# A change to a kernel

A Trainium2 kernel in raw Bass. Each change is traced through the code before it is run; then its result is given, and at the end why.

## The inputs

The reference program's inputs, by name, type and shape:

~~~text
x: float32 [2, 256, 256]
ctx_1024: float32 [2, 4096, 256]
mask_1x1xSxS2_if1: int32 [1, 1, 256, 4096]
mask_SxS2_ff0: float32 [256, 4096]
L0_xattn_Wq: float32 [256, 256]
L0_xattn_bq: float32 [256]
L0_xattn_Wk: float32 [256, 256]
L0_xattn_bk: float32 [256]
L0_xattn_Wv: float32 [256, 256]
L0_xattn_bv: float32 [256]
L0_xattn_Wo: float32 [256, 256]
L0_xattn_bo: float32 [256]
L0_attn_norm_w: float32 [256]
L0_attn_in_w: float32 [1024, 256]
L0_attn_in_b: float32 [1024]
L0_attn_dwa_k: float32 [512, 1, 4]
L0_attn_dwa_b: float32 [512]
L0_attn_A: float32 [512, 16]
L0_attn_Bm: float32 [16, 512]
L0_attn_sym_k: float32 [512, 1, 9]
L0_attn_sym_b: float32 [512]
L0_attn_pw_w: float32 [512, 512]
L0_attn_pw_b: float32 [512]
L0_attn_ha_w: float32 [256, 512]
L0_attn_ha_b: float32 [256]
L0_attn_hb_w: float32 [256, 512]
L0_attn_hb_b: float32 [256]
L0_attn_fuse_w: float32 [512, 512]
L0_attn_fuse_b: float32 [512]
L0_attn_out_w: float32 [256, 512]
L0_attn_out_b: float32 [256]
L0_ffn_ln1_g: float32 [256]
L0_ffn_ln1_b: float32 [256]
L0_ffn_w1: float32 [1024, 256]
L0_ffn_b1: float32 [1024]
L0_ffn_ln2_g: float32 [1024]
L0_ffn_ln2_b: float32 [1024]
L0_ffn_w2: float32 [256, 1024]
L0_ffn_b2: float32 [256]
L1_xattn_Wq: float32 [256, 256]
L1_xattn_bq: float32 [256]
L1_xattn_Wk: float32 [256, 256]
L1_xattn_bk: float32 [256]
L1_xattn_Wv: float32 [256, 256]
L1_xattn_bv: float32 [256]
L1_attn_Wq: float32 [256, 1024]
L1_attn_Wk: float32 [256, 1024]
L1_attn_Wv: float32 [256, 1024]
L1_attn_Wo: float32 [1024, 256]
L1_ffn_expert_embeddings: float32 [8, 256]
L1_ffn_first_linear: float32 [8, 512, 256]
L1_ffn_second_linear: float32 [8, 256, 512]
~~~

## The kernel

This version passes the check below. Parts that the changes do not touch are left out, as marked.

~~~python
import itertools
from contextlib import ExitStack
import numpy as np
import concourse.bass as bass
from concourse import mybir
F32 = mybir.dt.float32
BF16 = mybir.dt.bfloat16
I32 = mybir.dt.int32
ALU = mybir.AluOpType
ACT = mybir.ActivationFunctionType
AX = mybir.AxisListType
P = 128
B, S, S2, D = 2, 256, 4096, 256
T = B * S
TT = T // P
CT = D // P
H, DH = 16, 16
G = 4
# ... lines 19 to 21 left out
CH = 512
NCH = S2 // CH
ROWS = 6 * DH
KROWS = ROWS + 3
# ... lines 26 to 28 left out
Q_PARTS = (0, 1, 2, 0, 1, 0)
# ... lines 30 to 41 left out
COLS = {"bq": 2, "bk": 2, "in_b": 8, "dwa_b": 4, "sym_b": 4, "pw_b": 4, "ha_b": 2, "hb_b": 2,
        "fuse_b": 4, "norm_w": 2, "dwa_k": 16, "sym_k": 36, "bq1": 2, "bk1": 2}
ROW_NAMES = {"bo": 256, "out_b": 256, "g1": 256, "b1": 256, "w1b": 1024, "g2": 1024, "b2": 1024,
             "w2b": 256, "bv": 256, "bv1": 256}
GROUPS = B * (H // 4)
QUARTERS = 4
# ... lines 48 to 56 stand in the diff
    for name, n in sizes.items():
        out[name] = at
        at += n
    return out, at
COL_AT, N_COLS = offsets(COLS)
# ... lines 62 to 67 stand in the diff
    for c in range(NCH + LAG):
        for i in range(2):
            if c < NCH:
                keys[0, c, i] = next(turn)
            if c >= LAG:
                values[0, c - LAG, i] = next(turn)
    for pair in range(2):
        tops[0, pair] = next(turn)
    for gg in range(GROUPS):
# ... lines 77 to 101 left out
def build(nc, t):
    ctx = ExitStack()
    with ctx:
        arena = ctx.enter_context(nc.sbuf_tensor("arena", [P, 53120], F32))
        psum = ctx.enter_context(nc.psum_tensor("psum", [P, 8, 512], F32))
        def sem(name):
            return ctx.enter_context(nc.semaphore(name))
        def f32(at, n):
            return arena[:, at:at + n]
        def b16(at, n):
            return arena[:, at:at + n // 2].bitcast(BF16)
        KST = [b16(8192 * i, 16384).rearrange("p (j n) -> p j n", j=G) for i in range(2)]
        CTX = [f32(16384 + 1024 * i, 1024).rearrange("p (c n) -> p c n", c=CT) for i in range(SLOTS)]
        K32 = [f32(22528 + 512 * i, 512) for i in range(3)]
# ... lines 116 to 118 left out
        MASKB = b16(33296, 8192).rearrange("p (t n) -> p t n", t=2)
        QST = b16(37392, 8192).rearrange("p (h n) -> p h n", h=H)
        PR = [f32(41488 + 1024 * i, 1024) for i in range(4)]
        KPT = [b16(45584 + 768 * i, 1536).rearrange("p (r n) -> p r n", r=3) for i in range(3)]
        CTXS = f32(47888, 256)
        X = f32(48144, 1024).rearrange("p (t c) -> p t c", t=TT)
        PVS = f32(49168, 256)
        CTXN = f32(49424, 1024).rearrange("p (t c) -> p t c", t=TT)
        at = 50448
        IDENT = f32(at, 128); at += 128
        IDENTB = b16(at, 128); at += 64
        COLT = f32(at, N_COLS); at += N_COLS
        BV = f32(at, 256); at += 256
        MX = [f32(at + 32 * i, 32) for i in range(2)]; at += 64
        ONESB2 = b16(at, 2); at += 1
        M8 = f32(at, 8); at += 8
        MR = f32(at, 8); at += 8
        MPART = b16(at, 24).rearrange("p (m r) -> p m r", r=3); at += 12
        RINV = f32(at, 8).rearrange("p (t j) -> p t j", t=2); at += 8
        BN = f32(at, 48); at += 48
# ... lines 139 to 150 stand in the diff
        WV = f32(52608, 512).rearrange("p (c f) -> p c f", c=CT)
        def col(name, i):
            return COLT[:, COL_AT[name] + i:COL_AT[name] + i + 1]
# ... lines 154 to 191 left out
        UH = f32(26624, 4096).rearrange("p (t f) -> p t f", t=TT)
# ... lines 193 to 215 left out
        PM = [f32(at, 512).rearrange("p (t n) -> p t n", t=2) for at in (40960, 41472, 46096, 46608)]
# ... lines 217 to 243 left out
        at = 52096
# ... lines 245 to 252 left out
        ESUM = f32(at, 4); at += 4
# ... lines 254 to 256 left out
        FSUM = f32(at, 64); at += 64
# ... lines 258 to 264 left out
        kparts = nc.dram_tensor("kparts", [B, 3, D, S2], BF16, kind="Internal").ap()
        qparts = nc.dram_tensor("qparts", [3, D, T], BF16, kind="Internal").ap()
# ... lines 267 to 276 stand in the diff
        ln_var = sem("ln_var")
        ln_sd = sem("ln_sd")
        h_ready = sem("h_ready")
        ht_psum = sem("ht_psum")
# ... lines 281 to 287 stand in the diff
        k_split = sem("k_split")
        k_low = sem("k_low")
        k_stored = [sem(f"k_stored{i}") for i in range(3)]
        k_stacked = [[sem(f"k_stacked{i}_{q}") for q in range(QUARTERS)] for i in range(2)]
        ring_filled = sem("ring_filled")
        ring_drained = sem("ring_drained")
        s_ready = sem("s_ready")
        s_maxed = sem("s_maxed")
        m_step = sem("m_step")
        pv_done = sem("pv_done")
        pv_copied = sem("pv_copied")
# ... lines 299 to 305 stand in the diff
            b_out x_ready
            c_padded c_in c_in_copied c_a_weights c_conv_b c_sigmoid c_silu c_a c_a_copied
# ... lines 308 to 317 left out
        on = {name: sem(name) for name in SIGNALS}
        def by_part_of(ap):
# ... lines 320 to 326 stand in the diff
            return t["ctxT"][b].rearrange("(c p) n -> p c n", p=P)[:, :, c * CH:(c + 1) * CH]
        @block.sync
# ... lines 329 to 346 stand in the diff
                b, g = gg // GPB, gg % GPB
# ... lines 348 to 396 stand in the diff
                first_values_done(c + 2)
                load_ctx(1, c, 0)
            for gg in range(GROUPS - 2):
# ... lines 400 to 417 left out
            def load(dst, src, name):
                sp.dma_start(dst, src).then_inc(on[name], 16)
# ... lines 420 to 428 left out
            load(WO, by_part("woT"), "rows_loaded")
            load(WOUT, by_part("woutT"), "rows_loaded")
            load(ROWS_T, t["rows"][:, 0:N_FFN_ROWS].broadcast_to((P, N_FFN_ROWS)), "rows_loaded")
            sp.wait_ge(on["w_quantised"], 6)
            for dst, name in ((WHA, "whaT"), (WHB, "whbT"), (WFU, "wfuT")):
                load(dst, by_part(name), "mix_loaded")
# ... lines 435 to 441 stand in the diff
            sp.wait_ge(on["c_habm"], 1)
            load(CONST, t["consts"], "const_loaded")
            sp.wait_ge(on["c_fuse"], 4)
            load(CTXK[0], t["ctx"][0].rearrange("(k p) c -> p k c", p=P), "ctxk_loaded0")
            sp.wait_ge(on["c_out"], 4)
            def load_mask(n):
                unit, half = n // 2, n % 2
# ... lines 449 to 476 left out
            sp.dma_start(t["out"].rearrange("(t p) c -> p t c", p=P), X).then_inc(out_stored, 16)
            sp.wait_ge(out_stored, 16)
        @block.gpsimd
        def _(pool):
            nc.gpsimd.memset(IDENT, 0.0).then_inc(built, 1)
            nc.gpsimd.memset(IDENTB, 0.0).then_inc(built, 1)
            nc.gpsimd.memset(ONES, 1.0).then_inc(built, 1)
            nc.gpsimd.memset(ONESB2, 1.0).then_inc(built, 1)
            pool.wait_ge(built, 4)
            for m in (IDENT, IDENTB):
                nc.gpsimd.affine_select(out=m, in_=m, compare_op=ALU.not_equal, fill=1.0, base=0,
# ... lines 488 to 497 stand in the diff
            pool.wait_ge(on["c_padded"], 2)
            nc.gpsimd.memset(AWK, 0.0).then_inc(on["c_a_weights"], 1)
            nc.gpsimd.memset(ABIAS, 0.0).then_inc(on["c_a_weights"], 1)
            pool.wait_ge(on["c_a_weights"], 2)
            pool.wait_ge(on["bm_loaded"], 48)
# ... lines 503 to 509 left out
            for piece in range(16):
                pool.wait_ge(on["f_rope_part"], 3 * (piece + 1))
                i, half = piece % 8 // 2, piece % 2
# ... lines 513 to 520 left out
        def _(act):
            def load_ctx(c):
                act.dma_start(CTX[c], ctx_chunk(0, c)).then_inc(ctx_loaded[c], 16)
            def load_mask(i):
# ... lines 525 to 544 stand in the diff
                if r >= 3:
                    act.wait_ge(k_stored[r % 3], 16 * (r // 3))
                bias = COLT[:, COL_AT["bk"] + f:COL_AT["bk"] + f + 1]
                nc.scalar.activation(KPT[r % 3][:, 0, :], ring_bank(slot), ACT.Identity, bias=bias).then_inc(k_copied, 1)
                nc.scalar.activation(K32[r % 3], ring_bank(slot), ACT.Identity, bias=bias).then_inc(ring_drained, 1)
            def copy_values(b, c, i):
                slot, kc = VALUE_AT[b, c, i], 4 * c + 2 * i
                act.wait_ge(ring_filled, slot + 1)
                nc.scalar.activation(V[:, kc:kc + 2, :, 0:DH],
                                     ring_bank(slot).rearrange("p (o h d) -> p o h d", o=2, h=H),
                                     ACT.Copy).then_inc(ring_drained, 1)
            def copy_tops(gg):
                for pair in range(2):
                    slot, b, j = TOP_AT[gg, pair], gg // GPB, G * (gg % GPB) + 2 * pair
                    act.wait_ge(ring_filled, slot + 1)
                    nc.scalar.activation(QST[ROWS:KROWS, j:j + 2, b * S:(b + 1) * S],
                                         ring_heads(slot)[ROWS:KROWS], ACT.Copy).then_inc(ring_drained, 1)
            def exps(step):
                for pair in range(2):
                    slot = EXP_AT[step, pair]
                    act.wait_ge(ring_filled, slot + 1)
                    if pair == 0 and step >= 4:
                        act.wait_ge(pv_done, step - 3)
                    nc.scalar.activation(PR[step % 4][:, pair * CH:(pair + 1) * CH], ring_bank(slot), ACT.Exp)\
                      .then_inc(ring_drained, 1)
            def copy_weighed(gg):
# ... lines 571 to 573 left out
                nc.scalar.activation(PVS, PV, ACT.Copy).then_inc(pv_copied, 1)
            def copy_context(gg):
                slot = CONTEXT_AT[gg]
                act.wait_ge(ring_filled, slot + 1)
# ... lines 578 to 590 stand in the diff
                    if m == KC // 2 - 1 and gg + 1 < GROUPS:
                        copy_tops(gg + 1)
# ... lines 593 to 605 left out
            def root():
                sqrts[0] += 1
                act.wait_ge(ln_var, sqrts[0])
                nc.scalar.activation(SD[:, 0:4], SD[:, 4:8], ACT.Sqrt).then_inc(ln_sd, 1)
            turns = [1]
            def copy_turned(dst, scale=None):
                for c in range(CT):
                    act.wait_ge(ht_psum, CT * turns[0] + c + 1)
                    if scale is None:
                        nc.scalar.activation(dst[:, c, :], psum[:, 6 + c, :], ACT.Copy).then_inc(ht_ready, 1)
                    else:
                        nc.scalar.activation(dst[:, c, :], psum[:, 6 + c, :], ACT.Identity,
                                             scale=col(scale, c)).then_inc(ht_ready, 1)
# ... lines 619 to 670 left out
            for n in range(8):
                act.wait_ge(on["d_hidden"], n + 1)
                part = UH[:, n // 2, n % 2 * 512:(n % 2 + 1) * 512]
# ... lines 674 to 694 left out
            for w in range(4):
                act.wait_ge(on["e_bias"], w + 1)
                signal(nc.scalar.activation(PE1[w % 2], PE1[w % 2], ACT.Exp, bias=ENB[:, w:w + 1],
                                            accum_out=ESUM[:, w:w + 1]), "e_exp")
# ... lines 699 to 711 left out
            def head_exps(n):
# ... lines 713 to 716 left out
                for qt in range(2):
                    seen = keys(n, qt)
                    signal(nc.scalar.activation(PM[n % 4][:, qt, 0:seen], src[:, qt, 0:seen], ACT.Exp, scale=DM ** -0.5,
                                                bias=FNB[:, 2 * n + qt:2 * n + qt + 1],
                                                accum_out=FSUM[:, 2 * n + qt:2 * n + qt + 1]), "f_exp")
# ... lines 722 to 751 left out
        def _(dve):
            dve.wait_ge(x_loaded, 16)
            for i in range(TT):
                nc.vector.bn_stats(BN[:, 6 * i:6 * i + 6], X[:, i, :]).then_inc(ln_step, 1)
# ... lines 756 to 760 left out
            nc.vector.tensor_scalar(SD[:, 4:8], mean[:, :, 1], 1e-5, None, ALU.add).then_inc(ln_var, 1)
            dve.wait_ge(ln_sd, 1)
            nc.vector.reciprocal(SD[:, 4:8], SD[:, 0:4]).then_inc(ln_step, 1)
            dve.wait_ge(ln_step, 2 * TT + 1)
# ... lines 765 to 792 stand in the diff
                if half == 0:
                    dve.wait_ge(mask_loaded[qt], 32)
                at = slice(half * 2 * CH, (half + 1) * 2 * CH)
                nc.vector.tensor_scalar(MASKB[:, qt, at], MASKI[:, qt, at], 0.0, MASKED, ALU.is_equal, ALU.mult)\
                  .then_inc(mask_step, 1)
            def row_tops(n):
                g, i = divmod(n, UNITS)
                col = QUARTERS * (i % 8) + i // 8
                dve.wait_ge(s_ready, n + 1)
                nc.vector.tensor_reduce(MX[g % 2][:, col:col + 1], unit_banks(n).rearrange("p b n -> p (b n)"),
                                        AX.X, ALU.max).then_inc(s_maxed, 1)
            def split_max(g):
                n = 5 * g
                dve.wait_ge(s_maxed, UNITS * (g + 1))
# ... lines 807 to 813 left out
                nc.vector.scalar_tensor_tensor(out=MR, in0=M8, scalar=-1.0, in1=MPART[:, :, 0],
                                               op0=ALU.mult, op1=ALU.subtract).then_inc(m_step, 1)
                dve.wait_ge(m_step, n + 3)
                nc.vector.tensor_copy(MPART[:, :, 1], MR).then_inc(m_step, 1)
                dve.wait_ge(m_step, n + 4)
                nc.vector.tensor_tensor(MPART[:, :, 2], MR, MPART[:, :, 1], ALU.subtract).then_inc(m_step, 1)
# ... lines 820 to 825 stand in the diff
                dve.wait_ge(norm_step, n + 1)
                out = CTXN[:, 2 * b:2 * b + 2, G * DH * g:G * DH * (g + 1)].rearrange("p t (j d) -> p t j d", j=G)
                nc.vector.tensor_tensor(out, turned[:, :, :, 0:DH],
                                        RINV.unsqueeze(3).broadcast_to((P, 2, G, DH)), ALU.mult)\
                  .then_inc(norm_step, 1)
                dve.wait_ge(norm_step, n + 2)
                flat = CTXN[:, 2 * b:2 * b + 2, G * DH * g:G * DH * (g + 1)]
                bv = BV[:, G * DH * g:G * DH * (g + 1)].unsqueeze(1).broadcast_to((P, 2, G * DH))
                nc.vector.tensor_tensor(flat, flat, bv, ALU.add).then_inc(norm_step, 1)
# ... lines 835 to 840 left out
            def quantise_weights():
                dve.wait_ge(on["raw_loaded"], 32)
# ... lines 843 to 851 left out
                for n, (w, tw) in enumerate(((W1RAW, TW1), (W2RAW, TW2))):
# ... lines 853 to 855 left out
                    dve.wait_ge(signal, 3 * n + 1)
                    nc.vector.tensor_scalar(w, w, ROUND, 1.0, ALU.subtract, ALU.min).then_inc(signal, 1)
# ... lines 858 to 873 stand in the diff
                for i in range(2):
                    if c < NCH:
# ... lines 876 to 878 left out
                    for _ in range(UNITS_AT[c] // 2 - (c < NCH)):
                        row_tops(n)
                        if n == UNITS - 1:
# ... lines 882 to 889 stand in the diff
                gg, k = divmod(step, KC)
                if k == 5 and gg:
                    normalise(gg - 1)
                if k % 2 == 1 and step >= 3:
                    before = divmod(step // 2 - 1, KC // 2)
# ... lines 895 to 900 left out
            def root():
                roots[0] += 1
                dve.wait_ge(ln_sd, roots[0])
                mark(nc.vector.reciprocal(SD[:, 4:8], SD[:, 0:4]))
                done()
            def deviation(factor=1.0, eps=1e-5):
# ... lines 907 to 910 left out
                ins.then_inc(ln_var, 1)
# ... lines 912 to 933 left out
            for i in range(TT):
                centred(HS, X, i).then_inc(h_ready, 1)
            dve.wait_ge(h_ready, 2 * TT)
# ... lines 937 to 993 left out
            dve.wait_ge(on["rows_loaded"], 48)
# ... lines 995 to 1009 left out
            for n in range(8):
                i, half = n // 2, n % 2
# ... lines 1012 to 1043 left out
            for i in range(TT):
                centred(HLE, X, i).then_inc(h_ready, 1)
# ... lines 1046 to 1048 left out
            def mask_scores(w):
                for n in range(8):
                    half = n // 4
                    if n % 4 == 0:
                        dve.wait_ge(on[f"mask1_loaded{half}"], 16 * (w + 1))
# ... lines 1054 to 1066 left out
                nc.vector.tensor_tensor(ENB[:, one], CQ[:, one], ET[:, one], ALU.subtract).then_inc(on["e_bias"], 1)
# ... lines 1068 to 1088 left out
            for i in range(TT):
                centred(HLE, X, i).then_inc(h_ready, 1)
# ... lines 1091 to 1093 left out
            for piece in range(16):
                which, i, half = piece // 8, piece % 8 // 2, piece % 2
# ... lines 1096 to 1104 left out
                part = on["f_rope_part"]
                nc.vector.tensor_tensor(T2[piece % 2][:, :, 0:DM // 2], src[:, :, DM // 2:DM], lo, ALU.mult)\
                  .then_inc(part, 1)
                nc.vector.tensor_tensor(T2[piece % 2][:, :, DM // 2:DM], src[:, :, 0:DM // 2], hi, ALU.mult)\
                  .then_inc(part, 1)
                nc.vector.tensor_tensor(out, src, c, ALU.mult).then_inc(part, 1)
# ... lines 1111 to 1128 left out
            def scale_exps(n):
# ... lines 1130 to 1132 left out
                for qt in range(2):
                    part = PM[n % 4][:, qt, 0:keys(n, qt)]
# ... lines 1135 to 1156 left out
            for i in range(TT):
                centred(HLE, X, i).then_inc(h_ready, 1)
# ... lines 1159 to 1181 left out
            nc.vector.tensor_tensor(gap, best2, best1, ALU.subtract).then_inc(on["g_logits"], 1)
# ... lines 1183 to 1208 left out
            for i in range(TT):
                dve.wait_ge(on["g_sel"], i + 1)
                nc.vector.tensor_tensor(SELW[:, i], SEL[:, i],
                                        weights[:, i, :].unsqueeze(2).broadcast_to((P, E, CAP)), ALU.mult)\
# ... lines 1213 to 1215 left out
                nc.vector.tensor_copy(SELT[:, k, :], psum[:, [0, 1, 0, 1][k], :]).then_inc(on["g_selt_copied"], 1)
            for i in range(TT):
                dve.wait_ge(on["g_out"], i + 1)
# ... lines 1219 to 1239 stand in the diff
            def project_keys(b, c, f):
                slot, n = KEY_AT[b, c, f], load_number(b, c, 0)
                pe.wait_ge(ctx_loaded[n % SLOTS], 16 * (n // SLOTS + 1))
                ring_free(slot)
                for k in range(CT):
                    last = nc.tensor.matmul(ring_bank(slot), WK[:, k, f * P:(f + 1) * P], CTX[n % SLOTS][:, k, :],
                                            start=(k == 0), stop=(k == CT - 1))
                last.then_inc(ring_filled, 1)
            def project_values(b, c, i):
                slot, n = VALUE_AT[b, c, i], load_number(b, c, b)
                pe.wait_ge(ctx_loaded[n % SLOTS], 16 * (n // SLOTS + 1))
# ... lines 1251 to 1257 left out
            def scores(n, masked):
                g, i = divmod(n, UNITS)
                quarter, j, qt, b = i // 8, i % 8 // 2, i % 2, g // GPB
                if n >= 2:
                    pe.wait_ge(s_maxed, n - 1)
                if i % 8 == 0:
                    pe.wait_ge(k_stacked[g % 2][quarter], 96 * (g // 2 + 1))
                q = QST[0:ROWS, G * (g % GPB) + j, b * S + qt * P:b * S + (qt + 1) * P]
                for half in range(2):
                    at = slice((2 * quarter + half) * CH, (2 * quarter + half + 1) * CH)
                    out = unit_banks(n)[:, half, :]
                    last = nc.tensor.matmul(out, q, KST[g % 2][0:ROWS, j, at], start=True, stop=not masked,
                                            skip_group_check=True)
                    if masked:
                        last = nc.tensor.matmul(out, IDENTB, MASKB[:, qt, at], start=False, stop=True,
                                                skip_group_check=True)
                last.then_inc(s_ready, 1)
# ... lines 1275 to 1284 left out
            def turned_scores(step, masked):
                gg, kc = divmod(step, KC)
                b, g = divmod(gg, GPB)
                if kc == 0:
                    pe.wait_ge(ring_drained, TOP_AT[gg, 1] + 1)
                    pe.wait_ge(kones_loaded[gg % 2], 16)
# ... lines 1291 to 1305 left out
            def weigh_values(step):
# ... lines 1307 to 1309 left out
                pe.wait_ge(ring_drained, EXP_AT[step, 1] + 1)
# ... lines 1311 to 1316 left out
            def turn_context(gg):
# ... lines 1318 to 1320 left out
                for qt in range(2):
                    last = nc.tensor.transpose(ring_bank(slot)[:, qt * P:(qt + 1) * P], PVS[:, qt * P:(qt + 1) * P],
                                               IDENT)
                last.then_inc(ring_filled, 1)
# ... lines 1325 to 1331 stand in the diff
                            scores(n, masked)
                            n += 1
                        project_values(0, c - LAG, i)
                        for _ in range(UNITS_AT[c] // 2 - (c < NCH)):
                            scores(n, masked)
                            n += 1
                turn_max(0)
                for gg in range(GROUPS):
                    for m in range(KC // 2):
                        if m == KC // 2 - 1 and gg + 1 < GROUPS:
# ... lines 1342 to 1349 stand in the diff
                            turn_context(gg - 1)
                        if gg or m:
# ... lines 1352 to 1355 left out
                        if gg + 1 == GROUPS and m == KC // 4:
                            pe.wait_ge(on["w_summed"], 2)
                            pe.wait_ge(s_maxed, GROUPS * UNITS)
                            nc.tensor.matmul(psum[:, 0, 0:2], ONES, WSUM, start=True, stop=True)\
                              .then_inc(on["w_total"], 1)
# ... lines 1361 to 1380 stand in the diff
                attend(True)
            with pe.Else():
                attend(False)
            turns = [1]
            def turn(src, need, sem_=None):
                pe.wait_ge(ht_ready, CT * turns[0])
                for c in range(CT):
# ... lines 1388 to 1392 left out
                    last.then_inc(ht_psum, 1)
                turns[0] += 1
            def turned():
                pe.wait_ge(ht_ready, CT * turns[0])
# ... lines 1397 to 1413 left out
            pe.wait_ge(on["rows_loaded"], 48)
# ... lines 1415 to 1421 left out
            pe.wait_ge(on["mix_loaded"], 80)
            pe.wait_ge(on["bm_loaded"], 48)
# ... lines 1424 to 1490 left out
            for n in range(8):
                i, half = n // 2, n % 2
# ... lines 1493 to 1503 left out
            for i in range(TT):
                pe.wait_ge(on["d_turned2_copied"], i + 1)
# ... lines 1506 to 1512 stand in the diff
                linear(psum[:, f, :], WQ1, hs, f, "e_q")
            pe.wait_ge(on["e_q_copied"], CT)
# ... lines 1515 to 1557 left out
            for w in range(4):
                if w < 3:
# ... lines 1560 to 1566 stand in the diff
            turn(AO, 0)
            turned()
            for i in range(TT):
                linear_rows(psum[:, i, 0:256], tok(HTE, i), WV1, True, "e_out")
            turn(HLE, 3 * TT, h_ready)
            turned()
            pe.wait_ge(on["qkv_loaded"], 64)
            def project(which, first_wait):
                for n in range(8):
                    i, half = n // 2, n % 2
# ... lines 1577 to 1697 left out
            for k in range(4):
                pe.wait_ge(on["g_selt_copied"], 4)
                for m in range(IT):
                    for e in (2 * k, 2 * k + 1):
                        half = e % 2
# ... lines 1703 to 1726 left out
def layout(inputs):
# ... lines 1728 to 1735 left out
    rows = {"bo": a["L0_xattn_bo"], "out_b": a["L0_attn_out_b"], "g1": a["L0_ffn_ln1_g"],
# ... lines 1737 to 1768 left out
~~~

## The check

Each version is built for the chip and then run in the instruction-level simulator with its race detector on. The run must end, and the outputs must be finite and agree with the reference within bounds. A version can fail by a data race, a semaphore race, a deadlock, NaN or inf, wrong values, a read of memory that it has not written, or a refusal by the build. The simulator fills memory that was never written with NaN and refuses most reads of bytes that still belong to an earlier tile. The race detector takes semaphore waits and drains, with what follows from them, as order. Queue order serves between TensorE's matmuls and transposes, except in the row-tile case below; on another engine it does not order a compute instruction's write after an earlier compute instruction's read, whatever the distance. It also counts as data races, when nothing orders them, two engines on one PSUM bank and 32-partition quadrant, reads included; two matmuls from different row tiles of one tiling mode into one bank and quadrant; and two Pool instructions in which different Q7 cores both read or both write the same 16 partitions, the cores being counted from each operand's start partition. A wait on an engine's compute instruction covers its earlier compute instructions. Most reads of SBUF or PSUM bytes last written under another tensor's name are refused, padding included.

## Change 1, to the kernel above

~~~diff
--- before.py
+++ after.py
@@ -48,9 +48,11 @@
 UNITS = 8 * QUARTERS
 RING = 3
 SLOTS = 6
-LAG = 4
+LAG = 3
+BRANCH = 4
 AHEAD = 6
-UNITS_AT = {5: 6, 6: 6, 7: 6, 8: 6, 9: 4, 10: 4, 11: 6}
+RAMP = 5
+UNITS_AT = {4: 4, 5: 4, 6: 4, 7: 4, 8: 4, 9: 4, 10: 8}
 CONSTS = {"upper": P, "slots": CAP, "experts": E, "cos": 2 * DM, "sin": 2 * DM, "causal": 2 * S}
 def offsets(sizes):
     at, out = 0, {}
@@ -62,6 +64,8 @@
 ROW_AT, N_ROWS = offsets(ROW_NAMES)
 CONST_AT, N_CONSTS = offsets(CONSTS)
 N_FFN_ROWS = ROW_AT["bv"]
+def units_by(step):
+    return min(UNITS + step + 1 + min(AHEAD, (step + 1) // RAMP), GROUPS * UNITS)
 def ring_slots():
     turn = itertools.count()
     keys, values, exps, tops, contexts = {}, {}, {}, {}, {}
@@ -139,12 +143,15 @@
         MV = f32(at, 8); at += 8
         SD = f32(at, 8); at += 8
         FLAGF = f32(at, 4); at += 4
+        MSUM = f32(at, 8); at += 8
+        TABLES = f32(at, 2); at += 2
         FLAG = arena[0:1, at:at + 1].bitcast(I32); at += 1
         ONES = f32(at, 128); at += 128
         AW = f32(at, IT * DS).rearrange("p (t s) -> p t s", t=IT); at += IT * DS
         assert at <= 52096, at
         MASKI = arena[:, 8192:8192 + 8192].bitcast(I32).rearrange("p (t n) -> p t n", t=2)
         HN = f32(41488, 1024).rearrange("p (t c) -> p t c", t=TT)
+        UNREAD = [b16(43536 + 512 * i, 1024) for i in range(4)]
         HT = f32(42512, 1024).rearrange("p (c n) -> p c n", c=CT)
         WQ = f32(37392, 512).rearrange("p (c f) -> p c f", c=CT)
         WK = f32(52096, 512).rearrange("p (c f) -> p c f", c=CT)
@@ -267,10 +274,13 @@
         x_loaded = sem("x_loaded")
         cols_loaded = sem("cols_loaded")
         wq_loaded = sem("wq_loaded")
-        wkv_loaded = sem("wkv_loaded")
+        wk_loaded = sem("wk_loaded")
+        wv_loaded = sem("wv_loaded")
+        bv_loaded = sem("bv_loaded")
         mask_loaded = [sem(f"mask_loaded{i}") for i in range(2)]
         built = sem("built")
         kones_loaded = [sem(f"kones_loaded{i}") for i in range(2)]
+        mask_summed = sem("mask_summed")
         mask_counted = sem("mask_counted")
         mask_step = sem("mask_step")
         ln_step = sem("ln_step")
@@ -281,7 +291,6 @@
         ht_ready = sem("ht_ready")
         q_psum = sem("q_psum")
         q_split = sem("q_split")
-        q_ready = sem("q_ready")
         q_stacked = sem("q_stacked")
         ctx_loaded = [sem(f"ctx_loaded{i}") for i in range(SLOTS)]
         k_copied = sem("k_copied")
@@ -299,7 +308,7 @@
         norm_step = sem("norm_step")
         out_stored = sem("out_stored")
         SIGNALS = """
-            bm_loaded raw_loaded mix_loaded rows_loaded  bv1_loaded l1w_loaded
+            bm_loaded raw_loaded mix_loaded rows_loaded  l1w_loaded
             ctxt_loaded0 ctxt_loaded1 ctxk_loaded0 ctxk_loaded1 mask1_loaded0 mask1_loaded1
             qkv_loaded const_loaded emb_loaded w1e_loaded w2e_loaded
             w_summed w_total w_quantised
@@ -320,7 +329,9 @@
             return ap.rearrange("(c p) n -> p c n", p=P)
         block = ctx.enter_context(nc.Block())
         def piece_number(b, c, f):
-            return 2 + 2 * NCH * b + 2 * c + f
+            return f if b + c == 0 else CT + 2 * NCH * b + 2 * c + f
+        def query_piece(f):
+            return CT + f
         def load_number(b, c, again):
             return c + NCH * (b + again)
         def ctx_chunk(b, c):
@@ -329,18 +340,14 @@
         def _(sp):
             sp.dma_start(X, t["x"].rearrange("(t p) c -> p t c", p=P)).then_inc(x_loaded, 16)
             sp.dma_start(COLT, t["cols"]).then_inc(cols_loaded, 16)
+            sp.dma_start(WK, t["wkT"].rearrange("(c p) f -> p c f", p=P)).then_inc(wk_loaded, 16)
             sp.dma_start(WQ, t["wqT"].rearrange("(c p) f -> p c f", p=P)).then_inc(wq_loaded, 16)
-            sp.dma_start(WK, t["wkT"].rearrange("(c p) f -> p c f", p=P)).then_inc(wkv_loaded, 16)
-            sp.dma_start(WV, t["wvT"].rearrange("(c p) f -> p c f", p=P)).then_inc(wkv_loaded, 16)
-            sp.dma_start(arena[ROWS:KROWS, 0:8192], t["ones"]).then_inc(kones_loaded[0], 16)
-            sp.dma_start(BV, t["rows"][:, ROW_AT["bv"]:ROW_AT["bv"] + 256].broadcast_to((P, 256)))\
-              .then_inc(cols_loaded, 16)
-            sp.dma_start(AW, t["A"].rearrange("(t p) s -> p t s", p=P)).then_inc(on["bm_loaded"], 16)
+            sp.dma_start(WV, t["wvT"].rearrange("(c p) f -> p c f", p=P)).then_inc(wv_loaded, 16)
             def stored(r):
                 sp.wait_ge(k_stored[r % 3], 16 * (r // 3 + 1))
             def store_k(b, c, f):
                 r = piece_number(b, c, f)
-                sp.wait_ge(k_low, r - 1)
+                sp.wait_ge(k_low, r + 1)
                 sp.dma_start(kparts[b, :, f * P:(f + 1) * P, c * CH:(c + 1) * CH].rearrange("r p n -> p r n"),
                              KPT[r % 3]).then_inc(k_stored[r % 3], 16)
             def load_stack(gg, quarter):
@@ -348,49 +355,55 @@
                 at = slice(quarter * 2 * CH, (quarter + 1) * 2 * CH)
                 for r in range(6):
                     src = kparts[b, K_PARTS[r], g * G * DH:(g + 1) * G * DH, at]
-                    sp.dma_start(KST[gg % 2][DH * r:DH * (r + 1), :, at],
+                    sp.dma_start(KST[gg % 2][r:ROWS:6, :, at],
                                  src.rearrange("(j d) n -> d j n", d=DH)).then_inc(k_stacked[gg % 2][quarter], 16)
             def load_ctx(b, c, again):
                 n = load_number(b, c, again)
                 sp.dma_start(CTX[n % SLOTS], ctx_chunk(b, c)).then_inc(ctx_loaded[n % SLOTS], 16)
             def first_values_done(c):
                 sp.wait_ge(ring_drained, VALUE_AT[0, c, 1] + 1)
+            def three_stored(last):
+                for r in range(3):
+                    stored(last - r)
             for f in range(CT):
-                sp.wait_ge(q_ready, f + 1)
-                sp.dma_start(qparts[:, f * P:(f + 1) * P, :].rearrange("r p n -> p r n"), KPT[f])\
-                  .then_inc(k_stored[f], 16)
+                store_k(0, 0, f)
+            sp.dma_start(arena[ROWS:KROWS, 0:8192], t["ones"]).then_inc(kones_loaded[0], 16)
             for f in range(CT):
-                stored(f)
-            for r in range(6):
-                sp.dma_start(QST[DH * r:DH * (r + 1), :, :],
-                             qparts[Q_PARTS[r]].rearrange("(h d) n -> d h n", d=DH)).then_inc(q_stacked, 16)
-            for c in range(NCH):
+                r = query_piece(f)
+                sp.wait_ge(k_low, r + 1)
+                sp.dma_start(qparts[:, f * P:(f + 1) * P, :].rearrange("r p n -> p r n"), KPT[r % 3])\
+                  .then_inc(k_stored[r % 3], 16)
+            for c in range(1, NCH):
                 for f in range(CT):
                     store_k(0, c, f)
+                if c == 1:
+                    for f in range(CT):
+                        stored(query_piece(f))
+                    for r in range(6):
+                        sp.dma_start(QST[r:ROWS:6, :, :], qparts[Q_PARTS[r]].rearrange("(h d) n -> d h n", d=DH))\
+                          .then_inc(q_stacked, 16)
                 if c == 2:
-                    for r in range(3):
-                        stored(piece_number(0, 1, 1) - r)
+                    three_stored(piece_number(0, 1, 1))
                     load_stack(0, 0)
+                    sp.dma_start(BV, t["rows"][:, ROW_AT["bv"]:ROW_AT["bv"] + 256].broadcast_to((P, 256)))\
+                      .then_inc(bv_loaded, 16)
+                    sp.dma_start(AW, t["A"].rearrange("(t p) s -> p t s", p=P)).then_inc(on["bm_loaded"], 16)
                 if c == 3:
+                    sp.wait_ge(mask_step, 8)
+                    sp.dma_start(arena[ROWS:KROWS, 8192:16384], t["ones"]).then_inc(kones_loaded[1], 16)
                     first_values_done(0)
                     load_ctx(0, 6, 0)
                 if c == 4:
-                    for r in range(3):
-                        stored(piece_number(0, 3, 1) - r)
+                    three_stored(piece_number(0, 3, 1))
                     load_stack(0, 1)
-                    sp.wait_ge(mask_step, 8)
-                    sp.dma_start(arena[ROWS:KROWS, 8192:16384], t["ones"]).then_inc(kones_loaded[1], 16)
                     first_values_done(1)
                     load_ctx(0, 7, 0)
-                if c == 5:
-                    load_stack(1, 0)
                 if c == 6:
-                    for r in range(3):
-                        stored(piece_number(0, 5, 1) - r)
+                    three_stored(piece_number(0, 5, 1))
                     load_stack(0, 2)
-            for r in range(3):
-                stored(piece_number(0, 7, 1) - r)
+            three_stored(piece_number(0, 7, 1))
             load_stack(0, 3)
+            load_stack(1, 0)
             for quarter in range(1, QUARTERS):
                 load_stack(1, quarter)
             for c in range(SLOTS):
@@ -435,7 +448,7 @@
             sp.wait_ge(pv_done, 8 * KC)
             load(CTXT[0], by_part_of(t["ctxT"][0]), "ctxt_loaded0")
             sp.wait_ge(norm_step, 3 * NG)
-            load(BV, t["rows"][:, ROW_AT["bv1"]:ROW_AT["bv1"] + 256].broadcast_to((P, 256)), "bv1_loaded")
+            load(BV, t["rows"][:, ROW_AT["bv1"]:ROW_AT["bv1"] + 256].broadcast_to((P, 256)), "l1w_loaded")
             load(WQ1, by_part("wq1T"), "l1w_loaded")
             load(WK1, by_part("wk1"), "l1w_loaded")
             load(WV1, by_part("wv1T"), "l1w_loaded")
@@ -488,10 +501,16 @@
                                         pattern=[[-1, P]], channel_multiplier=1).then_inc(built, 1)
             nc.gpsimd.memset(V[:, :, :, DH:VW], 1.0).then_inc(built, 1)
             nc.gpsimd.memset(V_flat[:, KC * H * VW:KC * H * VW + 16], 0.0).then_inc(built, 1)
+            def low_part(r):
+                at = r % 3
+                nc.gpsimd.tensor_tensor(KPT[at][:, 2, :], K32[at], KPT[at][:, 1, :], ALU.subtract).then_inc(k_low, 1)
             for idx in range(4 * NCH):
                 pool.wait_ge(k_split, 2 * (idx + 1))
-                at = (idx + 2) % 3
-                nc.gpsimd.tensor_tensor(KPT[at][:, 2, :], K32[at], KPT[at][:, 1, :], ALU.subtract).then_inc(k_low, 1)
+                low_part(idx if idx < CT else idx + CT)
+                if idx == CT - 1:
+                    for f in range(CT):
+                        pool.wait_ge(q_split, 4 * (f + 1))
+                        low_part(query_piece(f))
             pool.wait_ge(pv_done, NG * KC)
             nc.gpsimd.memset(VAL[:, :, :, 0:4], 0.0).then_inc(on["c_padded"], 1)
             nc.gpsimd.memset(VAL[:, :, :, S + 4:PAD], 0.0).then_inc(on["c_padded"], 1)
@@ -525,20 +544,27 @@
                 qt, half = i // 2, i % 2
                 at = slice(half * 2048, (half + 1) * 2048)
                 act.dma_start(MASKI[:, qt, at], t["mask"][qt * P:(qt + 1) * P, at]).then_inc(mask_loaded[qt], 16)
-            load_ctx(0)
-            load_ctx(1)
+            for c in range(3):
+                load_ctx(c)
             load_mask(0)
             load_mask(1)
-            load_ctx(2)
+            act.wait_ge(built, 3)
+            nc.scalar.activation(TABLES[:, 0:1], ONES[:, 0:1], ACT.Sqrt)
+            act.wait_ge(ln_var, 1)
+            nc.scalar.activation(SD[:, 0:4], SD[:, 4:8], ACT.Sqrt).then_inc(ln_sd, 1)
+            load_ctx(3)
             load_mask(2)
             load_mask(3)
-            for c in range(3, SLOTS):
+            for c in range(4, SLOTS):
                 load_ctx(c)
-            act.wait_ge(ln_var, 1)
-            nc.scalar.activation(SD[:, 0:4], SD[:, 4:8], ACT.Sqrt).then_inc(ln_sd, 1)
-            for c in range(CT):
-                act.wait_ge(ht_psum, c + 1)
-                nc.scalar.activation(HT[:, c, :], psum[:, 2 + c, :], ACT.Copy).then_inc(ht_ready, 1)
+            def sum_mask(i):
+                qt, half = i // 4, i % 4
+                act.wait_ge(mask_step, i + 1)
+                if i >= 4:
+                    act.wait_ge(mask_summed, i - 3)
+                at = slice(half * 2 * CH, (half + 1) * 2 * CH)
+                nc.scalar.activation(UNREAD[i % 4], MASKB[:, qt, at], ACT.Copy, accum_out=MSUM[:, i:i + 1])\
+                  .then_inc(mask_summed, 1)
             def copy_keys(b, c, f):
                 slot, r = KEY_AT[b, c, f], piece_number(b, c, f)
                 act.wait_ge(ring_filled, slot + 1)
@@ -578,13 +604,20 @@
                 if gg:
                     act.wait_ge(norm_step, 3 * gg)
                 nc.scalar.activation(CTXS, ring_bank(slot)[:, 0:256], ACT.Copy).then_inc(ring_drained, 1)
-            act.wait_ge(cols_loaded, 32)
+            act.wait_ge(cols_loaded, 16)
             for c in range(NCH + LAG):
                 for i in range(2):
                     if c < NCH:
                         copy_keys(0, c, i)
                     if c >= LAG:
                         copy_values(0, c - LAG, i)
+                    if c == 2:
+                        for part in range(2 * i, 2 * i + 2):
+                            sum_mask(part)
+                    if c == 3:
+                        for part in range(4 + 2 * i, 6 + 2 * i):
+                            sum_mask(part)
+            nc.scalar.activation(TABLES[:, 1:2], ONES[:, 0:1], ACT.Exp)
             copy_tops(0)
             for gg in range(GROUPS):
                 for m in range(KC // 2):
@@ -765,28 +798,29 @@
             for i in range(TT):
                 nc.vector.tensor_scalar(HN[:, i, :], X[:, i, :], MV[:, 2 * i:2 * i + 1], SD[:, 4 + i:5 + i],
                                         ALU.subtract, ALU.mult).then_inc(h_ready, 1)
-            dve.wait_ge(cols_loaded, 32)
-            for f in range(CT):
-                n = 4 * f
+            for c in range(CT):
+                dve.wait_ge(ht_psum, c + 1)
+                nc.vector.tensor_copy(HT[:, c, :], psum[:, 2 + c, :]).then_inc(ht_ready, 1)
+            def split_queries(f):
+                n, at = 4 * f, query_piece(f) % 3
+                if query_piece(f) >= 3:
+                    dve.wait_ge(k_stored[at], 16)
                 dve.wait_ge(q_psum, f + 1)
-                nc.vector.tensor_scalar(K32[f], psum[:, f, :], COLT[:, COL_AT["bq"] + f:COL_AT["bq"] + f + 1],
+                nc.vector.tensor_scalar(K32[at], psum[:, f, :], COLT[:, COL_AT["bq"] + f:COL_AT["bq"] + f + 1],
                                         DH ** -0.5, ALU.add, ALU.mult).then_inc(q_split, 1)
                 dve.wait_ge(q_split, n + 1)
-                nc.vector.tensor_copy(KPT[f][:, 0, :], K32[f]).then_inc(q_split, 1)
+                nc.vector.tensor_copy(KPT[at][:, 0, :], K32[at]).then_inc(q_split, 1)
                 dve.wait_ge(q_split, n + 2)
-                nc.vector.tensor_tensor(K32[f], K32[f], KPT[f][:, 0, :], ALU.subtract).then_inc(q_split, 1)
+                nc.vector.tensor_tensor(K32[at], K32[at], KPT[at][:, 0, :], ALU.subtract).then_inc(q_split, 1)
                 dve.wait_ge(q_split, n + 3)
-                nc.vector.tensor_copy(KPT[f][:, 1, :], K32[f]).then_inc(q_split, 1)
-                dve.wait_ge(q_split, n + 4)
-                nc.vector.tensor_tensor(KPT[f][:, 2, :], K32[f], KPT[f][:, 1, :], ALU.subtract)\
-                  .then_inc(q_ready, 1)
+                nc.vector.tensor_copy(KPT[at][:, 1, :], K32[at]).then_inc(q_split, 1)
             def split_keys(b, c, f):
-                r = piece_number(b, c, f)
-                at = r % 3
-                dve.wait_ge(k_copied, r - 1)
+                at = piece_number(b, c, f) % 3
+                idx = 2 * NCH * b + 2 * c + f
+                dve.wait_ge(k_copied, idx + 1)
                 dve.wait_ge(ring_drained, KEY_AT[b, c, f] + 1)
                 nc.vector.tensor_tensor(K32[at], K32[at], KPT[at][:, 0, :], ALU.subtract).then_inc(k_split, 1)
-                dve.wait_ge(k_split, 2 * (r - 2) + 1)
+                dve.wait_ge(k_split, 2 * idx + 1)
                 nc.vector.tensor_copy(KPT[at][:, 1, :], K32[at]).then_inc(k_split, 1)
             def mask_part(i):
                 qt, half = i // 4, i % 4
@@ -820,6 +854,8 @@
             def normalise(gg):
                 b, g = gg // GPB, gg % GPB
                 n = 3 * gg
+                if gg == 0:
+                    dve.wait_ge(bv_loaded, 16)
                 dve.wait_ge(ring_drained, CONTEXT_AT[gg] + 1)
                 turned = CTXS.rearrange("p (t j e) -> p t j e", t=2, j=G)
                 nc.vector.reciprocal(RINV, turned[:, :, :, DH]).then_inc(norm_step, 1)
@@ -858,16 +894,20 @@
                     dve.wait_ge(signal, 3 * n + 2)
                     nc.vector.tensor_scalar(flat, w, -1.0, None, ALU.max).then_inc(signal, 1)
             n = 0
+            dve.wait_ge(cols_loaded, 16)
             for c in range(NCH + LAG):
-                if c < LAG + 1:
+                if c < BRANCH:
                     for i in range(2):
                         split_keys(0, c, i)
+                    if c == 0:
+                        for f in range(CT):
+                            split_queries(f)
                     if c in (1, 2):
                         for i in range(4):
                             mask_part(4 * (c - 1) + i)
-                    if c == LAG:
+                    if c == BRANCH - 1:
                         dve.wait_ge(mask_counted, 1)
-                        nc.vector.tensor_reduce(FLAGF[0:1, 0:1], psum[0:1, 3, :], AX.X, ALU.min).then_inc(mask_step, 1)
+                        nc.vector.tensor_reduce(FLAGF[0:1, 0:1], psum[0:1, 3, 0:8], AX.X, ALU.min).then_inc(mask_step, 1)
                         dve.wait_ge(mask_step, 9)
                         nc.vector.tensor_scalar(FLAG, FLAGF[0:1, 0:1], 0.0, None, ALU.is_lt).then_inc(mask_step, 1)
                     continue
@@ -882,8 +922,7 @@
                             split_max(0)
                         n += 1
             for step in range(GROUPS * KC):
-                n = step + UNITS + AHEAD
-                if n < GROUPS * UNITS:
+                for n in range(units_by(step - 1), units_by(step)):
                     row_tops(n)
                     if n % UNITS == UNITS - 1:
                         split_max(n // UNITS)
@@ -1219,21 +1258,6 @@
                 x_ready(nc.vector.tensor_tensor(X[:, i, :], X[:, i, :], psum[:, 4 + i, 0:256], ALU.add))
         @block.tensor
         def _(pe):
-            pe.wait_ge(built, 6)
-            for c in range(CT):
-                for i in range(TT):
-                    pe.wait_ge(h_ready, i + 1)
-                    last = nc.tensor.transpose(psum[:, 2 + c, i * P:(i + 1) * P], HN[:, i, c * P:(c + 1) * P],
-                                               IDENT)
-                last.then_inc(ht_psum, 1)
-            pe.wait_ge(wq_loaded, 16)
-            pe.wait_ge(ht_ready, CT)
-            for f in range(CT):
-                for c in range(CT):
-                    last = nc.tensor.matmul(psum[:, f, :], WQ[:, c, f * P:(f + 1) * P], HT[:, c, :],
-                                            start=(c == 0), stop=(c == CT - 1))
-                last.then_inc(q_psum, 1)
-            pe.wait_ge(wkv_loaded, 32)
             def ring_free(slot):
                 if slot >= RING:
                     pe.wait_ge(ring_drained, slot + 1 - RING)
@@ -1325,7 +1349,7 @@
             def attend(masked):
                 pe.wait_ge(q_stacked, 96)
                 n = 0
-                for c in range(LAG + 1, NCH + LAG):
+                for c in range(BRANCH, NCH + LAG):
                     for i in range(2):
                         if c < NCH:
                             project_keys(0, c, i)
@@ -1342,8 +1366,8 @@
                             turn_max(gg + 1)
                         for step in (KC * gg + 2 * m, KC * gg + 2 * m + 1):
                             turned_scores(step, masked)
-                            if step + UNITS + AHEAD < GROUPS * UNITS:
-                                scores(step + UNITS + AHEAD, masked)
+                            for n in range(units_by(step - 1), units_by(step)):
+                                scores(n, masked)
                         if keys_at(gg, m):
                             project_keys(1, *keys_at(gg, m))
                         if gg and m == 1:
@@ -1361,20 +1385,32 @@
                 weigh_values(GROUPS * KC - 2)
                 weigh_values(GROUPS * KC - 1)
                 turn_context(GROUPS - 1)
-            for c in range(LAG + 1):
+            pe.wait_ge(wk_loaded, 16)
+            for f in range(CT):
+                project_keys(0, 0, f)
+            pe.wait_ge(built, 6)
+            for c in range(CT):
+                for i in range(TT):
+                    pe.wait_ge(h_ready, i + 1)
+                    last = nc.tensor.transpose(psum[:, 2 + c, i * P:(i + 1) * P], HN[:, i, c * P:(c + 1) * P],
+                                               IDENT)
+                last.then_inc(ht_psum, 1)
+            pe.wait_ge(wq_loaded, 16)
+            pe.wait_ge(ht_ready, CT)
+            for f in range(CT):
+                for c in range(CT):
+                    last = nc.tensor.matmul(psum[:, f, :], WQ[:, c, f * P:(f + 1) * P], HT[:, c, :],
+                                            start=(c == 0), stop=(c == CT - 1))
+                last.then_inc(q_psum, 1)
+            pe.wait_ge(wv_loaded, 16)
+            for c in range(1, BRANCH):
                 for i in range(2):
                     project_keys(0, c, i)
                     if c >= LAG:
                         project_values(0, c - LAG, i)
-                if c == LAG - 1:
-                    pe.wait_ge(mask_step, 8)
-                    pe.wait_ge(built, 8)
-                    for qt in range(2):
-                        for n in range(NCH):
-                            last = nc.tensor.matmul(psum[0:1, 3, :], ONESB2[:, 0:1],
-                                                    MASKB[:, qt, n * CH:(n + 1) * CH],
-                                                    start=(qt + n == 0), stop=(qt == 1 and n == NCH - 1))
-                    last.then_inc(mask_counted, 1)
+            pe.wait_ge(built, 8)
+            pe.wait_ge(mask_summed, 8)
+            nc.tensor.matmul(psum[:, 3, 0:8], ONES, MSUM, start=True, stop=True).then_inc(mask_counted, 1)
             pe.wait_ge(mask_step, 10)
             any_masked = pe.value_load(FLAG, min_val=0, max_val=1)
             with pe.If(any_masked == 1):
@@ -1506,7 +1542,7 @@
                 linear_rows(psum[:, i, 0:256], tok(QHT, i), TW2, False, "d_down")
             turn(HLE, 2 * TT, h_ready)
             turned()
-            pe.wait_ge(on["l1w_loaded"], 48)
+            pe.wait_ge(on["l1w_loaded"], 64)
             pe.wait_ge(on["x_ready"], 3 * TT)
             hs = [HTE[:, c, :] for c in range(CT)]
             for f in range(CT):
@@ -1560,7 +1596,6 @@
                     key_scores(w + 1)
                 turn_exps(w)
                 weigh_context(w)
-            pe.wait_ge(on["bv1_loaded"], 16)
             pe.wait_ge(on["e_masked"], 32)
             bias_rows([psum[:, i, 0:256] for i in range(TT)], BV[0:1, :])
             pe.wait_ge(on["e_normed"], 4)
~~~

### Trace

**Step 1. Hunks in order.**
- Constants: LAG 4→3, new BRANCH 4, RAMP 5, `UNITS_AT` for c = 4..10.
- `units_by(step)` replaces the fixed lookahead.
- Arena: MSUM (8) and TABLES (2) are added; UNREAD lies at 43536..45584.
- Semaphores: wkv_loaded is split into wk/wv, bv_loaded and mask_summed are new, q_ready and bv1_loaded go.
- `piece_number`, `query_piece`: keys of chunk 0 are pieces 0,1; queries are 2,3.
- SP: DMA order, k_low target r+1, stacks written with partitions `r:ROWS:6`.
- Layer 1 BV load counts in l1w_loaded (64).
- Pool: `low_part` also covers queries.
- ACT: loads reordered, two TABLES activations, `sum_mask`; the HT copy is gone.
- DVE: HT copy, `split_queries`, flag from psum bank 3 columns 0:8, ramped `row_tops`.
- PE: first key projections come before the transposes; mask count is one fp32 matmul; ramped `scores`.

**Step 2. Space.** From 50448: IDENT 50576, IDENTB 50640, COLT (90) 50730, BV 50986, MX 51050, ONESB2 51051, M8 51059, MR 51067, MPART 51079, RINV 51087, BN 51135, MV 51143, SD 51151, FLAGF 51155, MSUM 51163, TABLES 51165, FLAG 51166, ONES 51294. AW has 802 words left; IT*DS is defined in lines left out. The old limit was 812, so only a size of 803 to 812 would trip `assert at <= 52096`.

**Step 3. Does UNREAD hit live data?** HT ends at 43536 and KPT starts at 45584. UNREAD covers exactly PR[2] and PR[3]. The first `exps` into PR[2] waits for a ring_filled that PE gives after `pe.wait_ge(mask_summed, 8)`, so those writes are ordered. Within UNREAD, i=4 reuses buffer 0 after `mask_summed >= 1`. Each input is 1024 bf16 wide, matching the output.

**Step 4. Piece numbers by hand.** Keys (0,0,0),(0,0,1) → 0,1; queries → 2,3; (0,1,0) → 2+2 = 4; (0,7,1) → 17; (1,0,0) → 18. Pool: idx 0,1 → pieces 0,1; queries 2,3; idx 2 → 4; idx 16 → 18. k_low after piece r is r+1, as `store_k` waits. `split_keys` waits k_copied idx+1 and k_split 2·idx+1; idx 2 gives 3 and 5, which agree.

**Step 5. Buffer reuse in KPT/K32.** Query 0 uses buffer 2, its first use. Query 1 uses buffer 0 after `dve.wait_ge(k_stored[at], 16)`: piece 0 is stored, which follows Pool's read of K32[0]. ACT r=4 waits k_stored[1] ≥ 16 (piece 1); r=5 waits k_stored[2] ≥ 16 (query 0); r=6 waits k_stored[0] ≥ 32 (query 1). Each later store on a semaphore follows the wait for the earlier one, so two DMAs never share an uncertain count.

**Step 6. Reads of the DRAM parts.** `load_stack(0,0)` needs pieces 0 and 4. `three_stored(5)` waits k_stored[2] ≥ 32, [1] ≥ 32, [0] ≥ 32: pieces 0..5. At c=4 it is 9,8,7 with 64,48,48, covering 6..9. At c=6 it is 13,12,11. Last it is 17,16,15. The query stack waits 16 on [2] and 32 on [0].

**Step 7. Stepped partitions.** `KST[gg % 2][r:ROWS:6, :, at]` names r, r+6, …, r+90: 16 partitions, against a source of [16, 4, 1024]. The step sits in dim 0 of a DMA pattern; the Trainium skill's "DMA: Bandwidth & Descriptors" warns of later dims stepping partitions, which is not this form. QST takes the same row order 6d+r, so each product pairs the same parts as before. The six DMAs interleave but share no byte; a detector comparing bounding ranges would object, and nothing printed shows one.

**Step 8. Overlaid loads.** QST lies over WQ: the chain q matmul → q_psum → q_split → k_low → store → `stored(query_piece(f))` precedes the QST DMAs. KST[1] lies over MASKI: the ones and `load_stack(1, 0)` are issued after `sp.wait_ge(mask_step, 8)`, and `sum_mask` reads MASKB, not MASKI.

**Step 9. Opening queues, checked for a cycle.** PE projects keys 0,1, then transposes, queries, c=1..3. DVE gives HN and HT before waiting on keys. ACT's sqrt precedes its ring work, and `built >= 3` covers ONES, since Pool's third memset writes it. ACT's r=5 wait needs query 0: PE has issued that before c=1, DVE splits it at c=0, Pool's `low_part` follows idx 1. ACT at c=3 i=0 waits mask_step 5,6, which DVE gives at c=2 after keys (0,2,1), already copied. DVE's mask_counted wait needs mask_summed 8, from ACT's c=3, which depends on nothing later in DVE. No cycle.

**Step 10. PSUM.** Do early keys meet banks 0..3? The ring_bank definition is left out. The old count wrote bank 3 amid ring use and the old queries were read from banks 0,1 beside key projections; two ring banks elsewhere and units of two adjacent banks leave 0..3 for units. DVE copies bank 2 while PE writes bank 3; ht_ready ≥ 2 precedes further use. The flag matmul writes bank 3, DVE reads after mask_counted, PE waits mask_step 10. Unit 0 follows q_stacked, hence the reads of banks 0,1.

**Step 11. Mask flag.** `ONES` [128,128] and `MSUM` [128,8] are both fp32 in SBUF; the output is 8 fp32 columns in one bank. All eight MSUM columns are written by `accum_out`. The ISA takes Copy with an accumulator like any function. Sums are negative when anything is masked and zero otherwise. MASKED itself is left out.

**Step 12. Units.** c=4..7: per i one after keys and 4//2−1 = 1 more, 16 in all; c=8, 9: 4 each; c=10: 8. Total 32 = UNITS. Quarter 1 (n=8) starts at c=6, its stack issued after key chunk 4; quarter 2 (n=16) at c=8, after chunk 6; quarter 3 (n=24) at c=10, after chunk 7. Context 6 needs values 0 (PE c=3) and context 7 values 1 (PE c=4), in time for keys at c=6, 7.

**Step 13. Ramp.** units_by(-1)=32, so step 0 does unit 32. Step 4: 38, from 36 at step 3, two units 36,37. Step 26: 64, so unit 63 and `split_max(1)` precede `turn_max(1)` ahead of step 30. From step 29 (68) the next is n=68 at step 30, i.e. step+38, the old distance. The cap is 256. PE and DVE run the same ranges. Unit 64 now falls at step 27 where it was 26, so SP has more slack to refill KST[0] than before.

**Step 14. Counts.** cols_loaded is 16 and both waiters use 16. BV: `dve.wait_ge(bv_loaded, 16)` precedes `normalise(0)`. l1w_loaded gets four loads and PE waits 64, which also orders the later bias_rows read. AW still adds 16 to bm_loaded, waited at 48. ht_ready still reaches 2 before `turns = [1]`. Whether a left-out line waits on an old count is not visible.

**Step 15. Weighing.** No fault was found. The riskiest new access is query piece 3 writing K32[0]/KPT[0] over key piece 0, closed by `dve.wait_ge(k_stored[at], 16)`. Residual risks are the stepped-partition DMAs in the detector and the unseen bank map. The forecast is a pass.

Verdict before the run: it passes the check (chance of passing: 84 in 100).

### Result

The version passed the check. It also gave the right result on a Trainium2 chip.

## Why change 1 passed

A near version deadlocked:

~~~text
DeadlockException: Deadlock detected!
simulate(): machine quiescent with 53 timeline(s) still parked — deadlock:
  core 0 I-10468: parked on SemWait { wait: SyncWait { sync_type: semaphore, id: 146, ant_name: Some("s_maxed"), wait_mode: sem_ge_imm, wait_value: Some(37), wait_reg: None }, receive_overhead_ns: 29 }
  core 0 I-183: parked on SemWait { wait: SyncWait { sync_type: semaphore, id: 131, ant_name: Some("k_low"), wait_mode: sem_ge_imm, wait_value: Some(19), wait_reg: None }, receive_overhead_ns: 0 }
[cut]
~~~

From that version to this one:

~~~diff
--- before.py
+++ after.py
@@ -52,4 +52,5 @@
 BRANCH = 4
 AHEAD = 6
+RAMP = 5
 UNITS_AT = {4: 4, 5: 4, 6: 4, 7: 4, 8: 4, 9: 4, 10: 8}
 CONSTS = {"upper": P, "slots": CAP, "experts": E, "cos": 2 * DM, "sin": 2 * DM, "causal": 2 * S}
@@ -64,4 +65,6 @@
 CONST_AT, N_CONSTS = offsets(CONSTS)
 N_FFN_ROWS = ROW_AT["bv"]
+def units_by(step):
+    return min(UNITS + step + 1 + min(AHEAD, (step + 1) // RAMP), GROUPS * UNITS)
 def ring_slots():
     turn = itertools.count()
@@ -920,6 +923,5 @@
                         n += 1
             for step in range(GROUPS * KC):
-                n = step + UNITS + AHEAD
-                if n < GROUPS * UNITS:
+                for n in range(units_by(step - 1), units_by(step)):
                     row_tops(n)
                     if n % UNITS == UNITS - 1:
@@ -1365,6 +1367,6 @@
                         for step in (KC * gg + 2 * m, KC * gg + 2 * m + 1):
                             turned_scores(step, masked)
-                            if step + UNITS + AHEAD < GROUPS * UNITS:
-                                scores(step + UNITS + AHEAD, masked)
+                            for n in range(units_by(step - 1), units_by(step)):
+                                scores(n, masked)
                         if keys_at(gg, m):
                             project_keys(1, *keys_at(gg, m))
~~~

The easiest break is the seam between the prologue and the main loop. `UNITS_AT` now sums to 4·6 + 8 = 32 = `UNITS`, where the passing kernel had 6·4 + 4·2 + 6 = 38 = `UNITS + AHEAD`. So attend's prologue issues score units 0 to 31.

The near version still issued unit `step + UNITS + AHEAD`. Its step 0 jumped to unit 38, and units 32 to 37 were never issued on PE or reduced on DVE. `scores(38, masked)` executes `pe.wait_ge(s_maxed, n - 1)`, a wait for 37, while `row_tops` had run only 32 times. The message shows exactly `s_maxed` at 37. The wait for `k_low` at 19 is the store of piece 18, the first key piece of batch 1. It is likely a consequence, since PE stopped before projecting those keys; the lines that place that projection are left out.

`units_by` closes the seam. `units_by(-1)` = 32, so step 0 issues unit 32. Each range starts where the last ended, and PE and DVE iterate over the same ranges. At step 4 the range is 36 and 37, and from step 30 the distance is again 38. The cap is 256. The rule comes from the code and the message: a wait needs that many increments issued, and skipped units give none.

The trace in hindsight. The forecast was right. Steps 12 and 13 decided it: the prologue total of 32 meets `units_by(-1)` = 32, and the ranges recount as stated (36 and 37 at step 4, 63 at step 26, 68 at step 30). Step 15 nevertheless ranked the reuse of buffer 0 by query piece 3 as riskiest, not this seam.

Step 10 is false in "two ring banks elsewhere": the code prints `RING = 3`. That step also rested on the left-out `ring_bank` and `unit_banks`. The result settles its doubt about the bank map, step 2's doubt about AW's size, step 7's about stepped partitions in the detector, and step 14's about unseen waits on old counts.

To carry over. When a change alters how many work units a prologue issues, check that the main loop's first index equals that total on every engine, since a skipped unit leaves later counting waits short.
